# A change to a kernel

A Trainium2 kernel in raw Bass. Each change is traced through the code before it is run; then its result is given, and at the end why.

## The inputs

From the reference program:

~~~python
kernel_name = 'mk_adaln_ffn_d2_seqx_r8_970bf7'
~~~

The reference program's inputs, by name, type and shape:

~~~text
x: float32 [2, 512, 128]
cond_1024: float32 [2, 128]
itok_BxS_2_50255: int32 [2, 512]
L0_cond_weight: float32 [128, 128]
L0_ffn_w1: float32 [512, 128]
L0_ffn_conv_w: float32 [512, 1, 3]
L0_ffn_conv_b: float32 [512]
L0_ffn_w2: float32 [128, 512]
L1_cond_time_maa_k: float32 [128]
L1_cond_time_maa_r: float32 [128]
L1_cond_w_recept: float32 [128, 128]
L1_cond_w_key: float32 [16, 128, 256]
L1_cond_w_value: float32 [16, 256, 128]
L1_ffn_gamma_x: float32 [128]
L1_ffn_gamma_slot: float32 [128]
L1_ffn_slot_embeds: float32 [8, 64, 128]
L1_ffn_w1: float32 [128, 512]
L1_ffn_w2: float32 [512, 128]
~~~

## The kernel

This version passes the check below. Parts that the changes do not touch are left out, as marked.

~~~python
import concourse.bass as bass
from concourse import mybir
from contextlib import ExitStack
def adaln_ffn_depth2_kernel(
    nc: bass.Bass,
    x: bass.AP,
    cond: bass.AP,
    token_ids: bass.AP,
    l0_cond_w: bass.AP,
    l0_w1: bass.AP,
    l0_conv_w: bass.AP,
    l0_conv_b: bass.AP,
# ... lines 13 to 24 left out
):
# ... lines 26 to 31 left out
    X = mybir.AxisListType.X
    P = 128
    B, S, D = x.shape
    H = l0_w1.shape[0]
    E, _, F = w_key.shape
    NS = slot_embeds.shape[0] * slot_embeds.shape[1]
# ... lines 38 to 40 left out
    T = N // P
    TB = S // P
    HC = H // P
    FC = F // P
    JS = NS // P
# ... lines 46 to 51 left out
    NCH = B * HC
# ... lines 53 to 56 left out
    MAGIC = 12582912.0
# ... lines 58 to 61 left out
    with ctx:
        def sb(name, shape, dt=fp32):
            return ctx.enter_context(nc.sbuf_tensor(name, shape, dt))
        def sem(name):
            return ctx.enter_context(nc.semaphore(name))
        x_sb = sb("x_sb", [P, T, D])
        w0 = sb("w0", [P, D])
# ... lines 69 to 74 stand in the diff
        vcols = sb("vcols", [P, HC + 4])
        cb = vcols[:, 0:HC]
        mk, mr, gx, gs = (vcols[:, HC + n:HC + n + 1] for n in range(4))
        ids = sb("ids", [T, P], i32)
        wr = sb("wr", [P, D])
# ... lines 80 to 84 left out
        ident = sb("ident", [P, P])
        ones = sb("ones", [P, P])
# ... lines 87 to 91 left out
        magic = sb("magic", [P, 2])
        neghalf = sb("neghalf", [P, TB])
        ys = sb("ys", [P, 2, B])
        w0sq = sb("w0sq", [P, D])
        dcol = sb("dcol", [P, 2, B])
        ddiag = sb("ddiag", [P, B, P])
        dvec = sb("dvec", [P, B, D])
        xTs = sb("xTs", [P, B, S])
        x1 = sb("x1", [P, T, D])
        xqf = sb("xqf", [P, T, D])
        xqh = sb("xqh", [P, B, S], fp32r)
        xql = sb("xql", [P, B, S], fp32r)
        stat = sb("stat", [P, 12, T])
        beta = sb("beta", [P, 8])
        w1t = sb("w1t", [P, HC, D])
        w2t = sb("w2t", [P, H])
        wq1T = sb("wq1T", [P, H], fp32r)
        wq2T = sb("wq2T", [P, HC, D], bf16)
        conv = sb("conv", [P, 2, S])
# ... lines 111 to 115 left out
        idf = sb("idf", [T, P])
        ecol = sb("ecol", [P, T])
# ... lines 118 to 122 left out
        NP = 4
# ... lines 124 to 133 left out
        hrel = conv
        hsq = sb("hsq", [P, NQ, QUAD, FC, C])
        eoh = perm[:, 0, :]
        eol = perm[:, 1, :]
        gate = sb("gate", [P, B, S])
# ... lines 139 to 144 stand in the diff
        seT = w2t
        seTh = wq1T
        seTl = sb("seTl", [P, NS], fp32r)
        rowsum = sb("rowsum", [P, 3, NL])
        prob = hsq[:, :, :, :, :].rearrange("p q a c n -> p (q a c n)")[:, 0:3 * S].rearrange("p (r n) -> p r n", r=3)
        dispP = wkey[:, :, :].rearrange("p e f -> p (e f)").rearrange("p (b i n) -> p b i n", b=B, i=TB)
# ... lines 151 to 156 left out
        def bank(k):
            return ps[:, 512 * k:512 * k + 512]
        x_in = [sem(f"x_in{b}") for b in range(B)]
        w0_in = sem("w0_in")
        w1_in = sem("w1_in")
# ... lines 162 to 168 left out
        conv_in = sem("conv_in")
# ... lines 170 to 174 left out
        const_ready = sem("const_ready")
        mod_ops = sem("mod_ops")
        dsum_ready = sem("dsum_ready")
        zTl_ready = sem("zTl_ready")
# ... lines 179 to 184 left out
        dcol_ready = sem("dcol_ready")
        dvec_ready = sem("dvec_ready")
        xT0_ready = sem("xT0_ready")
        xTs_ready = sem("xTs_ready")
        modl_ready = sem("modl_ready")
        x1_ready = sem("x1_ready")
        wabs_ready = sem("wabs_ready")
        wsum_ready = sem("wsum_ready")
        beta_ready = sem("beta_ready")
        w1t_ready = sem("w1t_ready")
        w2t_ready = sem("w2t_ready")
        w1T_ready = sem("w1T_ready")
        w2T_ready = sem("w2T_ready")
# ... lines 198 to 203 stand in the diff
        xqh_ready = sem("xqh_ready")
        xql_ready = sem("xql_ready")
        h_ready = sem("h_ready")
        centre_ready = sem("centre_ready")
        taps_done = sem("taps_done")
        g_ready = sem("g_ready")
# ... lines 210 to 227 left out
        id_ops = sem("id_ops")
        ecolT_ready = sem("ecolT_ready")
        ecol_ready = sem("ecol_ready")
# ... lines 231 to 257 left out
        z_ready = sem("z_ready")
# ... lines 259 to 263 left out
        zT_ready = sem("zT_ready")
# ... lines 265 to 270 left out
        dispP_ready = sem("dispP_ready")
        combP_ready = sem("combP_ready")
        slots_ready = sem("slots_ready")
        slotsT_ready = sem("slotsT_ready")
# ... lines 275 to 279 left out
        res_ready = sem("res_ready")
        stored = sem("stored")
        NCONST = 12
# ... lines 283 to 307 stand in the diff
        def is_dispatch(u):
            return u % (JS + TB) < JS
        def n_dispatch(u):
            return JS * (u // (JS + TB)) + min(u % (JS + TB) + 1, JS)
# ... lines 312 to 315 left out
        def _(sp):
# ... lines 317 to 319 left out
            sp.dma_start(w1_sb[:, :, :], l0_w1.rearrange("(c p) d -> p c d", p=P)).then_inc(w1_in, 16)
            sp.dma_start(w2_sb[:, :], l0_w2).then_inc(w2_in, 16)
# ... lines 322 to 333 left out
        def _(pool):
            pool.memset(ones[:, :], 1.0).then_inc(const_ready, 1)
            pool.memset(ident[:, :], 0.0).then_inc(const_ready, 1)
            pool.memset(upper[:, :], 1.0).then_inc(const_ready, 1)
            pool.wait_ge(const_ready, 3)
# ... lines 339 to 350 left out
            pool.iota(iota_s[:, :], pattern=[[1, N]], base=0, channel_multiplier=0,
                      allow_small_or_imprecise_dtypes=True).then_inc(const_ready, 1)
            pool.wait_ge(dcol_ready, 1)
            pool.wait_ge(const_ready, 10)
            pool.tensor_tensor(dcol[:, 1, :], dcol[:, 0, :], neghalf[:, 0:B], ALU.pow).then_inc(drms_ready, 1)
            pool.wait_ge(slot_ready, 1)
            pool.wait_ge(const_ready, NCONST)
            pool.tensor_tensor(diag[:, :, :], ident[:, :].unsqueeze(1).to_broadcast([P, T, P]),
                               route[:, 3, :].unsqueeze(2).to_broadcast([P, T, P]), ALU.mult).then_inc(diag_ready, 1)
# ... lines 360 to 363 left out
            pool.tensor_tensor(rowsum[:, 2, 0:JS], stat[:, 10, 0:JS], neghalf[:, 0:JS], ALU.pow).then_inc(serms, 1)
# ... lines 365 to 368 left out
            for b in range(B):
                c = slice(TB * b, TB * b + TB)
                pool.wait_ge(zsum_ready, TB * (b + 1))
                pool.tensor_scalar(stat[:, 8, c], stat[:, 0, c], 1e-24, None, ALU.max).then_inc(zclip_ready, 1)
                pool.wait_ge(zclip_ready, b + 1)
                pool.tensor_tensor(stat[:, 9, c], stat[:, 8, c], neghalf[:, :], ALU.pow).then_inc(zrms_ready, 1)
        @block.scalar
        def _(act):
# ... lines 377 to 379 left out
            act.dma_start(cw[:, :, :], l0_conv_w.rearrange("(c p) o k -> p c (o k)", p=P)).then_inc(conv_in, 16)
            act.dma_start(vrows[0:HC, :], l0_conv_b.rearrange("(c p) -> c p", p=P)).then_inc(vec_in, 16)
            for n, v in enumerate((maa_k, maa_r, gamma_x, gamma_slot)):
                act.dma_start(vrows[HC + n:HC + n + 1, :], v.rearrange("(o p) -> o p", o=1)).then_inc(vec_in, 16)
# ... lines 384 to 389 stand in the diff
            act.wait_ge(drow_ready, 1)
# ... lines 391 to 396 stand in the diff
                act.wait_ge(xqT_ready, b + 1)
                act.activation(xqh[:, b, :], bank(b), ACT.Copy).then_inc(xqh_ready, 1)
            act.wait_ge(w2T_ready, 1)
            act.activation(wq2T[:, :, :], bank(6).rearrange("p (c d) -> p c d", c=HC), ACT.Identity,
                           bias=magic[:, 1:2]).then_inc(wq2_ready, 1)
            def slot_rows(half):
                act.wait_ge(row_ready, half + 1)
                act.activation(slotrow[:, HALF * half:HALF * half + HALF], bank(7), ACT.Copy)\
                    .then_inc(slotrow_ready, 1)
            def centre_tap(k):
# ... lines 407 to 421 stand in the diff
                if t >= 2:
                    act.wait_ge(hqT_ready, t - 1)
                act.activation(hr2[:, t % 2, :], tail_bank("G", t), ACT.Identity, bias=magic[:, 0:1],
                               scale=stat[:, 5, t:t + 1]).then_inc(hround_ready, 1)
            def take_hidden(t):
# ... lines 427 to 429 left out
                act.activation(hq[:, t % 2, :, :], tail_bank("Q", t).rearrange("p (c n) -> p c n", c=HC),
                               ACT.Identity, bias=magic[:, 1:2]).then_inc(hq_ready, 1)
# ... lines 432 to 435 left out
            def take_xk_hi(t):
                act.wait_ge(xkT_ready, t + 1)
                if t >= 2:
                    act.wait_ge(disp_added, t - 1)
                act.activation(xkh[:, t % 2, :], tail_bank("K", t)[:, 0:P], ACT.Copy).then_inc(xkh_ready, 1)
# ... lines 441 to 445 left out
                    slot_rows(k - 1)
            for s in range(STEPS):
# ... lines 448 to 464 stand in the diff
            act.activation(wrT[:, :], bank(3)[:, 0:D], ACT.Copy).then_inc(wrTs_ready, 1)
            for q in range(NQ):
# ... lines 467 to 471 left out
            act.wait_ge(gam_ready, 2)
            act.activation(seT[:, :], bank(2), ACT.Copy, scale=beta[:, 3:4]).then_inc(seT_ready, 1)
# ... lines 474 to 479 stand in the diff
            def z_squares(b):
                act.wait_ge(zT_ready, b + 1)
                for i in range(TB):
                    t = TB * b + i
                    act.activation(zsq[:, b, P * i:P * i + P], bank(6 + b)[:, P * i:P * i + P], ACT.Square,
                                   accum_out=stat[:, 0, t:t + 1]).then_inc(zsum_ready, 1)
            def take_zn_hi(b):
# ... lines 487 to 495 stand in the diff
                    act.wait_ge(probT_ready, u - 2)
                act.activation(prob[:, u % 3, :], bank(u % 4), ACT.Exp, bias=rowsum[:, 0, u:u + 1],
                               accum_out=rowsum[:, 1, u:u + 1]).then_inc(exp_ready, 1)
            def take_dispP(u):
                b, j = u // (JS + TB), u % (JS + TB)
                act.wait_ge(probT_ready, u + 1)
# ... lines 502 to 507 stand in the diff
                    take_dispP(u - 2)
            for b in range(B):
# ... lines 510 to 514 left out
        def _(dve):
            dve.wait_ge(condT_ready, 1)
            dve.tensor_copy(condT[:, :], bank(6)[:, 0:B]).then_inc(mod_ops, 1)
            dve.wait_ge(mod_ops, 1)
            dve.tensor_scalar(ys[:, 0, :], condT[:, :], IN_SCALE, None, ALU.mult).then_inc(mod_ops, 1)
            dve.wait_ge(mod_ops, 2)
            dve.tensor_tensor(ys[:, 1, :], ys[:, 0, :], ys[:, 0, :], ALU.mult).then_inc(mod_ops, 1)
            dve.wait_ge(w0_in, 16)
            dve.tensor_tensor(w0sq[:, :], w0[:, :], w0[:, :], ALU.mult).then_inc(mod_ops, 1)
            dve.wait_ge(ids_in, 16)
# ... lines 525 to 609 stand in the diff
            dve.wait_ge(se_in, 16)
            for j in range(JS):
                dve.scalar_tensor_tensor(sen[:, j, :], se[:, j, :], 1.0, se[:, j, :], ALU.mult, ALU.mult,
                                         accum_out=stat[:, 11, j:j + 1]).then_inc(sestat, 1) if j == JS - 1 else \
                    dve.scalar_tensor_tensor(sen[:, j, :], se[:, j, :], 1.0, se[:, j, :], ALU.mult, ALU.mult,
                                             accum_out=stat[:, 11, j:j + 1])
            dve.wait_ge(sestat, 1)
            dve.tensor_scalar(stat[:, 10, 0:JS], stat[:, 11, 0:JS], 1e-24, None, ALU.max).then_inc(sestat, 1)
            dve.tensor_copy(xT[:, :, 0:1], condT[:, :].unsqueeze(2)).then_inc(edge_ready, 1)
# ... lines 619 to 634 stand in the diff
                    dve.wait_ge(gT_ready, t + 1)
                    dve.tensor_reduce(stat[:, 4, t:t + 1], tail_bank("G", t), X, ALU.max,
                                      apply_absolute_value=True).then_inc(hstat, 1)
                elif part == 1:
                    dve.wait_ge(hstat, 4 * t + 1)
                    dve.tensor_scalar(stat[:, 7, t:t + 1], stat[:, 4, t:t + 1], 1e-5, 1.0 / 127.0,
                                      ALU.max, ALU.mult).then_inc(hstat, 1)
                else:
                    dve.wait_ge(hstat, 4 * t + 2)
                    dve.reciprocal(stat[:, 5, t:t + 1], stat[:, 7, t:t + 1]).then_inc(hstat, 1)
                    dve.tensor_scalar(stat[:, 6, t:t + 1], stat[:, 7, t:t + 1], beta[:, 5:6], None, ALU.mult)\
                        .then_inc(hstat, 1)
            def one_hot(t):
                dve.wait_ge(const_ready, NCONST)
                dve.wait_ge(disp_added, t - NP + 1)
                dve.tensor_scalar(perm[:, t % NP, :], iota_s[:, :], route[:, 3, t:t + 1], None, ALU.is_equal)\
                    .then_inc(perm_late, 1)
            def residual(t):
                dve.wait_ge(o_ready, t + 1)
                dve.wait_ge(hstat, 4 * t + 4)
                dve.scalar_tensor_tensor(xn[:, t, :], tail_bank("O", t)[:, 0:D], stat[:, 6, t:t + 1], x_sb[:, t, :],
                                         ALU.mult, ALU.add).then_inc(xn_ready, 1)
            def token_shift(q):
# ... lines 658 to 664 left out
                dve.tensor_tensor(dx[:, :], xT[:, b, o:o + 2 * P], cur, ALU.subtract).then_inc(dx_ready, 1)
# ... lines 666 to 672 left out
            def take_xk_lo(t):
                dve.wait_ge(xkh_ready, t + 1)
                dve.tensor_tensor(xkl[:, t % 2, :], tail_bank("K", t)[:, 0:P], xkh[:, t % 2, :], ALU.subtract)\
                    .then_inc(xkl_ready, 1)
            for k in range(HC):
                outer_tap(k, True)
# ... lines 679 to 705 stand in the diff
                        dve.tensor_scalar(sen[:, j, :], se[:, j, :], rowsum[:, 2, j:j + 1], None, ALU.mult)\
                            .then_inc(sen_ready, 1)
            dve.wait_ge(disp_added, T)
            dve.tensor_copy(dispT[:, HALF:N], bank(1)).then_inc(dispV_ready, 1)
            for q in range(NQ):
                dve.wait_ge(hrel_ready, q + 1)
                dve.tensor_tensor(hsq[:, q, :, :, :].rearrange("p a c n -> p (a c n)"), hrel[:, q % 2, :],
                                  bank(4 + q), ALU.mult).then_inc(hsq_ready, 1)
# ... lines 714 to 716 left out
            dve.tensor_tensor(seTl[:, :], seT[:, :], seTh[:, :], ALU.subtract).then_inc(seT_halves, 1)
            for hf in range(NH):
# ... lines 719 to 729 stand in the diff
                                      stat[:, 9, t:t + 1], None, ALU.mult).then_inc(zn_ready, 1)
# ... lines 731 to 742 stand in the diff
                        .then_inc(max_ready, 1)
                if 1 <= u <= NL:
                    v = u - 1
                    dve.wait_ge(exp_ready, v + 1)
                    dve.reciprocal(rowsum[:, 2, v:v + 1], rowsum[:, 1, v:v + 1]).then_inc(den_ready, 1)
                    if is_dispatch(v):
                        dve.wait_ge(den_ready, v + 1)
                        dve.tensor_scalar(prob[:, v % 3, :], prob[:, v % 3, :], rowsum[:, 2, v:v + 1], None,
                                          ALU.mult).then_inc(prob_ready, 1)
                if u >= 2 and not is_dispatch(u - 2):
                    b, i = (u - 2) // (JS + TB), (u - 2) % (JS + TB) - JS
# ... lines 754 to 760 stand in the diff
                dve.wait_ge(down_ready, b + 1)
                dve.tensor_copy(proc[:, b, :, :], bank(6).rearrange("p (j d) -> p j d", j=JS)).then_inc(proc_ready, 1)
                for i in range(TB):
                    t = TB * b + i
                    u = (JS + TB) * b + JS + i
                    dve.wait_ge(mix_ready, t + 1)
                    dve.wait_ge(den_ready, u + 1)
                    dve.scalar_tensor_tensor(res[:, t, :], mix_bank(t), rowsum[:, 2, u:u + 1],
                                             xn[:, t, :], ALU.mult, ALU.add).then_inc(res_ready, 1)
        @block.tensor
        def _(pe):
            mm = nc.tensor.matmul
            turn = nc.tensor.transpose
            pe.wait_ge(const_ready, 6)
            pe.wait_ge(cond_in, 16)
            turn(bank(6)[:, 0:B], crows[:, :], ident[0:B, 0:B]).then_inc(condT_ready, 1)
            for b in range(B):
                pe.wait_ge(x_in[b], 16)
# ... lines 779 to 790 stand in the diff
                    pe.wait_ge(mod_ops, 5)
                for i in range(TB):
# ... lines 793 to 801 stand in the diff
            mm(cnt, upper[:, :], oh, start=True, stop=False)
            for k in range(1, T):
                last = mm(cnt[:, E * k:T * E], onesb[:, :], oh[:, 0:(T - k) * E], start=False, stop=(k == T - 1))
# ... lines 805 to 823 stand in the diff
                last = turn(bank(6)[:, P * c:P * c + P], w2t[:, P * c:P * c + P], ident[:, :])
            last.then_inc(w2T_ready, 1)
            def slot_rows(half):
# ... lines 827 to 829 left out
                mm(bank(7), ones[:, :], diag[:, TB * half:TB * half + TB, :].rearrange("p t n -> p (t n)"),
                   start=True, stop=True).then_inc(row_ready, 1)
            def hidden(k):
                b, c = k // HC, k % HC
# ... lines 834 to 845 stand in the diff
                pe.wait_ge(g_ready, HC * (b + 1))
                if t == 0:
                    pe.wait_ge(slotrow_ready, NH)
                    pe.wait_ge(vcols_ready, 1)
                wait_tail_bank(pe, "G", t)
                for c in range(HC):
                    last = turn(tail_bank("G", t)[:, P * c:P * c + P], g[:, b, c, P * i:P * i + P], ident[:, :])
                last.then_inc(gT_ready, 1)
# ... lines 854 to 872 left out
            def turn_xk(t):
                pe.wait_ge(xk_ready, t // 2 + 1)
                wait_tail_bank(pe, "K", t)
                turn(tail_bank("K", t)[:, 0:P], xk[:, (t // 2) % 2, P * (t % 2):P * (t % 2) + P], ident[:, :])\
                    .then_inc(xkT_ready, 1)
            def dispatch(t):
                pe.wait_ge(perm_ready if t < NP else perm_late, t % NP + 1)
# ... lines 880 to 883 left out
                for half in range(NH):
                    pm = perm[:, t % NP, HALF * half:HALF * half + HALF]
                    last = mm(bank(half), xkl[:, t % 2, :], pm, start=False, stop=(t == T - 1))
                last.then_inc(disp_added, 1)
            for k in range(HC):
                hidden(k)
# ... lines 890 to 899 stand in the diff
                    down0(s - 2)
# ... lines 901 to 908 stand in the diff
            pe.wait_ge(taps_done, 2 * NCH)
            for j in range(JS):
                last = turn(bank(2)[:, P * j:P * j + P], sen[:, j, :], ident[:, :])
            last.then_inc(senT_ready, 1)
            pe.wait_ge(wr_in, 16)
            turn(bank(3)[:, 0:D], wr[:, :], ident[:, :]).then_inc(wrT_ready, 1)
# ... lines 915 to 931 left out
            for b in range(B):
                mm(bank(b), wrT[:, :], xr[:, b, :], start=True, stop=True).then_inc(rlog_ready, 1)
            pe.wait_ge(val_in, 16)
            pe.wait_ge(seT_ready, 1)
            for j in range(J):
                for a in range(EPT):
                    e = EPT * j + a
                    pe.wait_ge(hsq_ready, e // QUAD + 1)
                    eo = bank(2 + j // TB)[C * a:C * a + C, D * (j % TB):D * (j % TB) + D]
                    for c in range(FC):
                        last = mm(eo, hsq[:, e // QUAD, e % QUAD, c, :], wval[:, e, c, :],
                                  start=(c == 0), stop=(c == FC - 1))
                if j % TB == TB - 1:
# ... lines 945 to 963 stand in the diff
                    last = turn(bank(6 + b)[:, P * i:P * i + P], zn[:, TB * b + i, :], ident[:, :])
                last.then_inc(znT_ready, 1)
            def logits(u):
                b, k = u // (JS + TB), u % (JS + TB)
                pe.wait_ge(zTl_ready, b + 1)
# ... lines 969 to 979 left out
                mm(bank(u % 4), wl, mh, start=False, stop=True).then_inc(logit_ready, 1)
            def turn_prob(u):
# ... lines 982 to 984 left out
                if u >= 2:
                    if is_dispatch(u - 2):
                        pe.wait_ge(dispP_ready, n_dispatch(u - 2))
                    else:
                        pe.wait_ge(combP_ready, n_combine(u - 2))
# ... lines 990 to 1004 stand in the diff
                    n = KF * b + k
                    if n >= 4:
                        pe.wait_ge(hT_ready, n - 3)
                    mm(bank(n % 4), v1[:, P * k:P * k + P], slotsT[:, b, :], start=True, stop=True)\
                        .then_inc(up_ready, 1)
            def down1(b):
                pe.wait_ge(hT_ready, KF * (b + 1))
                if b == 0:
                    pe.wait_ge(slotsT_ready, B)
# ... lines 1014 to 1020 left out
            def combine(b):
                pe.wait_ge(proc_ready, b + 1)
                pe.wait_ge(combP_ready, TB * (b + 1))
                for i in range(TB):
                    t = TB * b + i
                    if t >= 3:
                        pe.wait_ge(res_ready, t - 2)
                    for j in range(JS):
                        last = mm(mix_bank(t), combP[:, b, j, P * i:P * i + P], proc[:, b, j, :],
# ... lines 1030 to 1046 stand in the diff
            down1(1)
            combine(1)
_INS = ['x', 'cond_1024', 'itok_BxS_2_50255', 'L0_cond_weight', 'L0_ffn_w1', 'L0_ffn_conv_w', 'L0_ffn_conv_b',
# ... lines 1050 to 1052 left out
def kernel(**inputs):
# ... lines 1054 to 1059 left out
    for name in _INS:
        a = _np.ascontiguousarray(inputs[name])
        arrays[f"in_{name}_dram"] = a
        args.append(nc.dram_tensor(f"in_{name}_dram", a.shape, _mybir.dt.from_np(a.dtype), kind="ExternalInput").ap())
    for i, (shape, dtype) in enumerate(_OUTS):
        dt = _mybir.dt.from_np(_np.dtype(dtype))
        args.append(nc.dram_tensor(f"out_{i}_dram", shape, dt, kind="ExternalOutput").ap())
# ... lines 1067 to 1070 left out
~~~

## The check

Each version is built for the chip and then run in the instruction-level simulator with its race detector on. The run must end, and the outputs must be finite and agree with the reference within bounds. A version can fail by a data race, a semaphore race, a deadlock, NaN or inf, wrong values, a read of memory that it has not written, or a refusal by the build. The simulator fills memory that was never written with NaN and refuses most reads of bytes that still belong to an earlier tile.

## Change 1, to the kernel above

~~~diff
--- before.py
+++ after.py
@@ -69,6 +69,8 @@
         w1_sb = sb("w1_sb", [P, HC, D])
         w2_sb = sb("w2_sb", [P, H])
         cw = sb("cw", [P, HC, 3])
+        cwb = sb("cwb", [P, HC, 3])
+        spare = sb("spare", [P, 2])
         crows = sb("crows", [B, P])
         condT = sb("condT", [P, B])
         vrows = sb("vrows", [HC + 4, P])
@@ -139,6 +141,7 @@
         zraw = x1[:, :, :].rearrange("p t d -> p (t d)")
         zn = xqf
         zsq = xTs
+        conv4 = [conv[:, 0, :], conv[:, 1, :], xTs[:, 0, :], xTs[:, 1, :]]
         zTh = xqh
         zTl = xql
         sen = w1t
@@ -198,6 +201,9 @@
         wq1_ready = sem("wq1_ready")
         wq2_ready = sem("wq2_ready")
         xstat = sem("xstat")
+        xround_act = sem("xround_act")
+        cwb_ready = sem("cwb_ready")
+        table_in = sem("table_in")
         xround = sem("xround")
         xq_ready = sem("xq_ready")
         xqT_ready = sem("xqT_ready")
@@ -283,25 +289,30 @@
         def lag_of_pair(s):
             return (s - 4) // 2 if s >= 4 and s % 2 == 0 and (s - 4) // 2 < PAIRS else None
         STEPS = T + 6
+        def h_bank(k):
+            return bank((2, 3, 0, 1)[k % 4])
         TURNS = []
         for step in range(STEPS):
-            if step < T:
-                TURNS.append(("G", step))
+            if 0 <= step - 5 < T:
+                TURNS.append(("K", step - 5))
             if 0 <= step - 1 < T:
                 TURNS.append(("Q", step - 1))
             if 0 <= step - 2 < T:
                 TURNS.append(("O", step - 2))
             if lag_of_pair(step) is not None:
                 TURNS.append(("N", lag_of_pair(step)))
-            if 0 <= step - 5 < T:
-                TURNS.append(("K", step - 5))
+            if step < T:
+                TURNS.append(("G", step))
         EMPTIED = {"G": hround_ready, "Q": hq_ready, "O": xn_ready, "N": xT_ready, "K": xkl_ready}
+        FOUR = TURNS.index(("G", 4))
+        RING = [4 + n % 4 if n < FOUR else (2, 3, 4, 5, 6, 7)[(n - FOUR) % 6] for n in range(len(TURNS))]
         def tail_bank(kind, n):
-            return bank(4 + TURNS.index((kind, n)) % 4)
+            return bank(RING[TURNS.index((kind, n))])
         def wait_tail_bank(pe, kind, n):
             at = TURNS.index((kind, n))
-            if at >= 4:
-                before, m = TURNS[at - 4]
+            earlier = [m for m in range(at) if RING[m] == RING[at]]
+            if earlier:
+                before, m = TURNS[earlier[-1]]
                 pe.wait_ge(EMPTIED[before], m + 1)
         def mix_bank(t):
             return bank((4, 5, 7)[t % 3])[:, 0:D]
@@ -384,6 +395,8 @@
             act.dma_start(wr[:, :], w_recept).then_inc(wr_in, 16)
             act.dma_start(se[:, :, :], slot_embeds.rearrange("e t d -> (e t) d").rearrange("(j p) d -> p j d", p=P))\
                 .then_inc(se_in, 16)
+            act.wait_ge(const_ready, 1)
+            act.activation(spare[:, 0:1], ones[:, 0:1], ACT.Silu).then_inc(table_in, 1)
             act.wait_ge(xT0_ready, 1)
             act.wait_ge(mod_ops, 2)
             act.activation(xTs[:, 0, :], bank(0), ACT.Copy, scale=ys[:, 0, 0:1]).then_inc(xTs_ready, 1)
@@ -391,6 +404,10 @@
             act.activation(dvec[:, :, :].rearrange("p b d -> p (b d)"), bank(2)[:, 0:B * D], ACT.Copy)\
                 .then_inc(dvec_ready, 1)
             act.wait_ge(const_ready, 9)
+            for t in range(TB, T):
+                act.wait_ge(xstat, 6)
+                act.activation(xqf[:, t, :], x1[:, t, :], ACT.Identity, bias=magic[:, 0:1],
+                               scale=stat[:, 2, t:t + 1]).then_inc(xround_act, 1)
             act.wait_ge(w1T_ready, 1)
             act.activation(wq1T[:, :], bank(5), ACT.Identity, bias=magic[:, 1:2]).then_inc(wq1_ready, 1)
             for b in range(B):
@@ -407,15 +424,15 @@
                 c = k % HC
                 act.wait_ge(h_ready, k + 1)
                 if k == 0:
-                    act.wait_ge(conv_in, 16)
                     act.wait_ge(vcols_ready, 1)
-                if k >= 2:
-                    act.wait_ge(g_ready, k - 1)
-                act.activation(conv[:, k % 2, :], bank(2 + k % 2), ACT.Identity, bias=cb[:, c:c + 1],
-                               scale=cw[:, c, 1:2]).then_inc(centre_ready, 1)
+                    act.wait_ge(cwb_ready, 1)
+                if k >= 4:
+                    act.wait_ge(g_ready, k - 3)
+                act.activation(conv4[k % 4], h_bank(k), ACT.Identity, bias=cb[:, c:c + 1],
+                               scale=cwb[:, c, 1:2]).then_inc(centre_ready, 1)
             def silu(k):
                 act.wait_ge(taps_done, 2 * (k + 1))
-                act.activation(g[:, k // HC, k % HC, :], conv[:, k % 2, :], ACT.Silu).then_inc(g_ready, 1)
+                act.activation(g[:, k // HC, k % HC, :], conv4[k % 4], ACT.Silu).then_inc(g_ready, 1)
             def round_hidden(t):
                 act.wait_ge(gT_ready, t + 1)
                 act.wait_ge(hstat, 4 * t + 3)
@@ -448,17 +465,17 @@
                 k = HC + s
                 if k < NCH:
                     centre_tap(k)
+                if 0 <= s - 5 < T:
+                    take_xk_hi(s - 5)
                 if k <= NCH:
                     silu(k - 1)
-                if s < T:
-                    round_hidden(s)
                 if 0 <= s - 1 < T:
                     take_hidden(s - 1)
                 q = lag_of_pair(s)
                 if q is not None:
                     take_xT(q)
-                if 0 <= s - 5 < T:
-                    take_xk_hi(s - 5)
+                if s < T:
+                    round_hidden(s)
             act.wait_ge(disp_added, T)
             act.activation(dispT[:, 0:HALF], bank(0), ACT.Copy).then_inc(dispA_ready, 1)
             act.wait_ge(wrT_ready, 1)
@@ -474,6 +491,7 @@
             for b in range(B):
                 act.wait_ge(rlog_ready, b + 1)
                 act.activation(gate[:, b, :], bank(b), ACT.Sigmoid).then_inc(gate_ready, 1)
+            act.activation(spare[:, 1:2], ones[:, 0:1], ACT.Exp).then_inc(table_in, 1)
             for hf in range(NH):
                 act.wait_ge(eo_ready, hf + 1)
                 act.activation(eoh[:, HALF * hf:HALF * hf + HALF], bank(2 + hf), ACT.Copy).then_inc(eoh_ready, 1)
@@ -487,9 +505,8 @@
                 act.wait_ge(znT_ready, b + 1)
                 act.activation(zTh[:, b, :], bank(6 + b), ACT.Copy).then_inc(zTh_ready, 1)
             z_squares(0)
+            take_zn_hi(0)
             z_squares(1)
-            take_zn_hi(0)
-            take_zn_hi(1)
             def exponent(u):
                 act.wait_ge(max_ready, u + 1)
                 if u >= 3:
@@ -502,6 +519,8 @@
                 act.activation(dispP[:, b, :, P * j:P * j + P], bank(4 + u % 2).rearrange("p (i n) -> p i n", i=TB),
                                ACT.Copy).then_inc(dispP_ready, 1)
             for u in range(NL + 2):
+                if u == 3:
+                    take_zn_hi(1)
                 if u < NL:
                     exponent(u)
                 if u >= 2 and is_dispatch(u - 2):
@@ -525,85 +544,104 @@
             dve.tensor_scalar(idi[:, 0, :], ids[:, :], E - 1, None, ALU.bitwise_and).then_inc(id_ops, 1)
             dve.wait_ge(id_ops, 1)
             dve.tensor_scalar(idi[:, 1, :], idi[:, 0, :], float(HASH), None, ALU.mult).then_inc(id_ops, 1)
+            dve.wait_ge(dsum_ready, 1)
+            dve.tensor_scalar(dcol[:, 0, :], bank(5)[:, 0:B], 1e-8, None, ALU.add).then_inc(dcol_ready, 1)
             dve.wait_ge(id_ops, 2)
             dve.tensor_scalar(idi[:, 2, :], idi[:, 1, :], E - 1, None, ALU.bitwise_and).then_inc(id_ops, 1)
+            dve.wait_ge(xT0_ready, 2)
+            dve.tensor_scalar(xTs[:, 1, :], bank(1), ys[:, 0, 1:2], None, ALU.mult).then_inc(mod_ops, 1)
             dve.wait_ge(id_ops, 3)
             dve.tensor_copy(idf[:, :], idi[:, 2, :]).then_inc(id_ops, 1)
-            dve.wait_ge(dsum_ready, 1)
-            dve.tensor_scalar(dcol[:, 0, :], bank(5)[:, 0:B], 1e-8, None, ALU.add).then_inc(dcol_ready, 1)
-            dve.wait_ge(xT0_ready, 2)
-            dve.tensor_scalar(xTs[:, 1, :], bank(1), ys[:, 0, 1:2], None, ALU.mult).then_inc(mod_ops, 1)
             dve.wait_ge(const_ready, 7)
-            dve.wait_ge(ecolT_ready, 1)
-            dve.tensor_copy(ecol[:, :], bank(7)[:, 0:T]).then_inc(ecol_ready, 1)
             dve.wait_ge(drms_ready, 1)
             for b in range(B):
                 dve.tensor_scalar(ddiag[:, b, :], ident[:, :], dcol[:, 1, b:b + 1], None, ALU.mult)\
                     .then_inc(ddiag_ready, 1)
+            dve.wait_ge(w1_in, 16)
+            dve.tensor_reduce(beta[:, 0:1], w1_sb[:, :, :].rearrange("p c d -> p (c d)"), X, ALU.add,
+                              apply_absolute_value=True).then_inc(wabs_ready, 1)
+            dve.wait_ge(ecolT_ready, 1)
+            dve.tensor_copy(ecol[:, :], bank(7)[:, 0:T]).then_inc(ecol_ready, 1)
             dve.wait_ge(ecol_ready, 1)
             dve.tensor_tensor(onehot[:, :, :], ecol[:, :].unsqueeze(2).to_broadcast([P, T, E]),
                               iota_e[:, :].unsqueeze(1).to_broadcast([P, T, E]), ALU.is_equal)\
                 .then_inc(onehot_ready, 1)
-            dve.wait_ge(w1_in, 16)
-            dve.tensor_reduce(beta[:, 0:1], w1_sb[:, :, :].rearrange("p c d -> p (c d)"), X, ALU.add,
-                              apply_absolute_value=True).then_inc(wabs_ready, 1)
             dve.wait_ge(w2_in, 16)
             dve.tensor_reduce(beta[:, 1:2], w2_sb[:, :], X, ALU.add, apply_absolute_value=True)\
                 .then_inc(wabs_ready, 1)
+            def demodulate(b):
+                c = slice(TB * b, TB * b + TB)
+                dve.wait_ge(modl_ready, b + 1)
+                dve.wait_ge(dvec_ready, 1)
+                dve.tensor_tensor(x1[:, c, :], bank(3 + b).rearrange("p (t d) -> p t d", t=TB),
+                                  dvec[:, b, :].unsqueeze(1).to_broadcast([P, TB, D]), ALU.mult)\
+                    .then_inc(x1_ready, 1)
+                dve.wait_ge(x1_ready, b + 1)
+                dve.tensor_reduce(stat[:, 0, c], x1[:, c, :], X, ALU.max, apply_absolute_value=True)\
+                    .then_inc(xstat, 1)
+            def scale_of(b, part):
+                c = slice(TB * b, TB * b + TB)
+                if part == 0:
+                    dve.wait_ge(xstat, 3 * b + 1)
+                    dve.tensor_scalar(stat[:, 1, c], stat[:, 0, c], 1e-5, 1.0 / 127.0, ALU.max, ALU.mult)\
+                        .then_inc(xstat, 1)
+                else:
+                    dve.wait_ge(xstat, 3 * b + 2)
+                    dve.reciprocal(stat[:, 2, c], stat[:, 1, c]).then_inc(xstat, 1)
+            def rescale(b):
+                for t in range(TB * b, TB * b + TB):
+                    if b == 0:
+                        dve.wait_ge(xround, t + 1)
+                    else:
+                        dve.wait_ge(xround_act, t - TB + 1)
+                    dve.tensor_scalar(xqf[:, t, :], xqf[:, t, :], MAGIC, stat[:, 1, t:t + 1],
+                                      ALU.subtract, ALU.mult).then_inc(xq_ready, 1)
+            def take_xq_lo(b):
+                dve.wait_ge(xqh_ready, b + 1)
+                dve.tensor_tensor(xql[:, b, :], bank(b), xqh[:, b, :], ALU.subtract).then_inc(xql_ready, 1)
+            demodulate(0)
             dve.wait_ge(count_ready, 1)
             dve.tensor_tensor(picked[:, :, :], bank(7)[:, P:2 * P].rearrange("p (t e) -> p t e", t=T),
                               onehot[:, :, :], ALU.mult).then_inc(route_ops, 1)
+            scale_of(0, 0)
             dve.wait_ge(route_ops, 1)
             dve.tensor_reduce(route[:, 0, :], picked[:, :, :], X, ALU.add).then_inc(route_ops, 1)
+            scale_of(0, 1)
+            dve.wait_ge(xstat, 3)
+            for t in range(TB):
+                dve.tensor_scalar(xqf[:, t, :], x1[:, t, :], stat[:, 2, t:t + 1], MAGIC, ALU.mult, ALU.add)\
+                    .then_inc(xround, 1)
             dve.wait_ge(route_ops, 2)
             dve.tensor_scalar(route[:, 1, :], route[:, 0, :], float(C), NOWHERE, ALU.is_gt, ALU.mult)\
                 .then_inc(route_ops, 1)
             dve.scalar_tensor_tensor(route[:, 2, :], ecol[:, :], float(C), route[:, 0, :], ALU.mult, ALU.add)\
                 .then_inc(route_ops, 1)
+            dve.wait_ge(wsum_ready, 1)
+            dve.tensor_scalar(beta[:, 4:6], bank(6)[:, 0:2], 1.0 / (H * D), 1e-5, ALU.mult, ALU.max)\
+                .then_inc(beta_ready, 1)
+            rescale(0)
             dve.wait_ge(route_ops, 4)
             dve.scalar_tensor_tensor(route[:, 3, :], route[:, 1, :], -1.0, route[:, 2, :], ALU.add, ALU.add)\
                 .then_inc(slot_ready, 1)
-            dve.wait_ge(wsum_ready, 1)
-            dve.tensor_scalar(beta[:, 4:6], bank(6)[:, 0:2], 1.0 / (H * D), 1e-5, ALU.mult, ALU.max)\
-                .then_inc(beta_ready, 1)
             dve.wait_ge(beta_ready, 1)
             dve.reciprocal(beta[:, 6:8], beta[:, 4:6]).then_inc(beta_ready, 1)
+            dve.wait_ge(conv_in, 16)
+            dve.tensor_scalar(cwb[:, :, :], cw[:, :, :], beta[:, 4:5], None, ALU.mult).then_inc(cwb_ready, 1)
             dve.wait_ge(beta_ready, 2)
             w1f = w1_sb[:, :, :].rearrange("p c d -> p (c d)")
             w1tf = w1t[:, :, :].rearrange("p c d -> p (c d)")
             dve.tensor_scalar(w1tf, w1f, beta[:, 6:7], 1.0, ALU.mult, ALU.min).then_inc(w1t_ready, 1)
+            dve.tensor_scalar(w2t[:, :], w2_sb[:, :], beta[:, 7:8], 1.0, ALU.mult, ALU.min).then_inc(w2t_ready, 1)
             dve.wait_ge(w1t_ready, 1)
             dve.tensor_scalar(w1tf, w1tf, -1.0, MAGIC, ALU.max, ALU.add).then_inc(w1t_ready, 1)
-            dve.tensor_scalar(w2t[:, :], w2_sb[:, :], beta[:, 7:8], 1.0, ALU.mult, ALU.min).then_inc(w2t_ready, 1)
+            demodulate(1)
             dve.wait_ge(w2t_ready, 1)
             dve.tensor_scalar(w2t[:, :], w2t[:, :], -1.0, MAGIC, ALU.max, ALU.add).then_inc(w2t_ready, 1)
-            for b in range(B):
-                t0 = TB * b
-                dve.wait_ge(modl_ready, b + 1)
-                dve.wait_ge(dvec_ready, 1)
-                dve.tensor_tensor(x1[:, t0:t0 + TB, :], bank(3 + b).rearrange("p (t d) -> p t d", t=TB),
-                                  dvec[:, b, :].unsqueeze(1).to_broadcast([P, TB, D]), ALU.mult)\
-                    .then_inc(x1_ready, 1)
-                dve.wait_ge(x1_ready, b + 1)
-                c = slice(t0, t0 + TB)
-                dve.tensor_reduce(stat[:, 0, c], x1[:, c, :], X, ALU.max, apply_absolute_value=True)\
-                    .then_inc(xstat, 1)
-                dve.wait_ge(xstat, 4 * b + 1)
-                dve.tensor_scalar(stat[:, 1, c], stat[:, 0, c], 1e-5, 1.0 / 127.0, ALU.max, ALU.mult)\
-                    .then_inc(xstat, 1)
-                dve.wait_ge(xstat, 4 * b + 2)
-                dve.reciprocal(stat[:, 2, c], stat[:, 1, c]).then_inc(xstat, 1)
-                dve.tensor_scalar(stat[:, 3, c], stat[:, 1, c], beta[:, 4:5], None, ALU.mult).then_inc(xstat, 1)
-                dve.wait_ge(xstat, 4 * b + 4)
-                for t in range(t0, t0 + TB):
-                    dve.tensor_scalar(xqf[:, t, :], x1[:, t, :], stat[:, 2, t:t + 1], MAGIC, ALU.mult, ALU.add)\
-                        .then_inc(xround, 1)
-                for t in range(t0, t0 + TB):
-                    dve.wait_ge(xround, t + 1)
-                    dve.tensor_scalar(xqf[:, t, :], xqf[:, t, :], MAGIC, stat[:, 3, t:t + 1],
-                                      ALU.subtract, ALU.mult).then_inc(xq_ready, 1)
-                dve.wait_ge(xqh_ready, b + 1)
-                dve.tensor_tensor(xql[:, b, :], bank(b), xqh[:, b, :], ALU.subtract).then_inc(xql_ready, 1)
+            scale_of(1, 0)
+            scale_of(1, 1)
+            take_xq_lo(0)
+            rescale(1)
+            take_xq_lo(1)
             dve.wait_ge(vecT_ready, 1)
             dve.tensor_copy(vcols[:, :], bank(4)[:, 0:HC + 4]).then_inc(vcols_ready, 1)
             dve.wait_ge(vcols_ready, 1)
@@ -619,16 +657,14 @@
             dve.tensor_scalar(beta[:, 2:3], gx[:, :], float(D) ** 0.5, None, ALU.mult).then_inc(gam_ready, 1)
             dve.tensor_scalar(beta[:, 3:4], gs[:, :], gx[:, :], float(D), ALU.mult, ALU.mult).then_inc(gam_ready, 1)
             def outer_tap(k, first):
-                c = k % HC
-                h = bank(2 + k % 2)
-                cv = conv[:, k % 2, :]
+                c, h, cv = k % HC, h_bank(k), conv4[k % 4]
                 if first:
                     dve.wait_ge(centre_ready, k + 1)
-                    dve.scalar_tensor_tensor(cv[:, 1:S], h[:, 0:S - 1], cw[:, c, 0:1], cv[:, 1:S],
+                    dve.scalar_tensor_tensor(cv[:, 1:S], h[:, 0:S - 1], cwb[:, c, 0:1], cv[:, 1:S],
                                              ALU.mult, ALU.add).then_inc(taps_done, 1)
                 else:
                     dve.wait_ge(taps_done, 2 * k + 1)
-                    dve.scalar_tensor_tensor(cv[:, 0:S - 1], h[:, 1:S], cw[:, c, 2:3], cv[:, 0:S - 1],
+                    dve.scalar_tensor_tensor(cv[:, 0:S - 1], h[:, 1:S], cwb[:, c, 2:3], cv[:, 0:S - 1],
                                              ALU.mult, ALU.add).then_inc(taps_done, 1)
             def hidden_scale(t, part):
                 if part == 0:
@@ -679,27 +715,25 @@
                 outer_tap(k, False)
             for s in range(STEPS):
                 k = HC + s
+                if k < NCH:
+                    outer_tap(k, True)
+                if 0 <= s - 7 < T - NP:
+                    one_hot(s - 7 + NP)
+                if 0 <= s - 5 < T:
+                    take_xk_lo(s - 5)
                 if s < T:
                     hidden_scale(s, 0)
                 if k < NCH:
-                    outer_tap(k, True)
+                    outer_tap(k, False)
                 if s < T:
                     hidden_scale(s, 1)
-                if k < NCH:
-                    outer_tap(k, False)
-                elif 0 <= s - 2 < T:
+                if 0 <= s - 2 < T:
                     residual(s - 2)
                 if s < T:
                     hidden_scale(s, 2)
-                if k < NCH and s >= 2:
-                    residual(s - 2)
                 q = lag_of_pair(s)
                 if q is not None:
                     token_shift(q)
-                if 0 <= s - 5 < T:
-                    take_xk_lo(s - 5)
-                if 0 <= s - 7 < T - NP:
-                    one_hot(s - 7 + NP)
                 if s == 4:
                     dve.wait_ge(serms, 1)
                     for j in range(JS):
@@ -719,11 +753,11 @@
                 dve.wait_ge(eoh_ready, hf + 1)
                 hs = slice(HALF * hf, HALF * hf + HALF)
                 dve.tensor_tensor(eol[:, hs], bank(2 + hf), eoh[:, hs], ALU.subtract).then_inc(eol_ready, 1)
-            for b in range(B):
+            def gated(b):
                 dve.wait_ge(y_ready, b + 1)
                 dve.wait_ge(gate_ready, b + 1)
                 dve.tensor_tensor(zraw[:, S * b:S * b + S], bank(4 + b), gate[:, b, :], ALU.mult).then_inc(z_ready, 1)
-            for b in range(B):
+            def normalise(b):
                 dve.wait_ge(zrms_ready, b + 1)
                 for t in range(TB * b, TB * b + TB):
                     dve.tensor_scalar(zn[:, t, :], bank(6 + b)[:, P * (t % TB):P * (t % TB) + P],
@@ -731,12 +765,18 @@
             def take_zn_lo(b):
                 dve.wait_ge(zTh_ready, b + 1)
                 dve.tensor_tensor(zTl[:, b, :], bank(6 + b), zTh[:, b, :], ALU.subtract).then_inc(zTl_ready, 1)
+            gated(0)
+            normalise(0)
+            gated(1)
             take_zn_lo(0)
-            take_zn_lo(1)
             def take_slots(b):
                 dve.wait_ge(slots_ready, b + 1)
                 dve.tensor_scalar(slotsT[:, b, :], bank(6), beta[:, 2:3], None, ALU.mult).then_inc(slotsT_ready, 1)
             for u in range(NL + 2):
+                if u == 2:
+                    normalise(1)
+                if u == 4:
+                    take_zn_lo(1)
                 if u < NL:
                     dve.wait_ge(logit_ready, u + 1)
                     dve.tensor_reduce(rowsum[:, 0, u:u + 1], bank(u % 4), X, ALU.max, negate=True)\
@@ -754,7 +794,7 @@
                     dve.wait_ge(probT_ready, u - 1)
                     dve.tensor_copy(combP[:, b, :, P * i:P * i + P],
                                     bank(4 + u % 2).rearrange("p (j n) -> p j n", j=JS)).then_inc(combP_ready, 1)
-                if u == JS + TB:
+                if u == JS + TB + TB:
                     take_slots(0)
             take_slots(1)
             for b in range(B):
@@ -779,12 +819,9 @@
                 for i in range(TB):
                     last = turn(bank(b)[:, P * i:P * i + P], x_sb[:, TB * b + i, :], ident[:, :])
                 last.then_inc(xT0_ready, 1)
-                if b == 0:
-                    pe.wait_ge(mod_ops, 4)
-                    mm(bank(5)[:, 0:B], w0sq[:, :], ys[:, 1, :], start=True, stop=True).then_inc(dsum_ready, 1)
-                    pe.wait_ge(id_ops, 4)
-                    turn(bank(7)[:, 0:T], idf[:, :], ident[0:T, 0:T]).then_inc(ecolT_ready, 1)
-            for b in range(B):
+            pe.wait_ge(mod_ops, 4)
+            mm(bank(5)[:, 0:B], w0sq[:, :], ys[:, 1, :], start=True, stop=True).then_inc(dsum_ready, 1)
+            def modulated(b):
                 if b == 0:
                     pe.wait_ge(xTs_ready, 1)
                 else:
@@ -793,9 +830,13 @@
                     last = mm(bank(3 + b)[:, D * i:D * i + D], xTs[:, b, P * i:P * i + P], w0[:, :],
                               start=True, stop=True)
                 last.then_inc(modl_ready, 1)
+            modulated(0)
+            pe.wait_ge(id_ops, 4)
+            turn(bank(7)[:, 0:T], idf[:, :], ident[0:T, 0:T]).then_inc(ecolT_ready, 1)
             pe.wait_ge(ddiag_ready, B)
             mm(bank(2)[:, 0:B * D], ones[:, :], ddiag[:, :, :].rearrange("p b n -> p (b n)"),
                start=True, stop=True).then_inc(drow_ready, 1)
+            modulated(1)
             pe.wait_ge(onehot_ready, 1)
             cnt = bank(7)[:, P:2 * P]
             oh = onehot[:, :, :].rearrange("p t e -> p (t e)")
@@ -805,19 +846,18 @@
             last.then_inc(count_ready, 1)
             pe.wait_ge(wabs_ready, 2)
             mm(bank(6)[:, 0:2], ones[:, :], beta[:, 0:2], start=True, stop=True).then_inc(wsum_ready, 1)
-            pe.wait_ge(w1t_ready, 2)
-            for c in range(HC):
-                last = turn(bank(5)[:, P * c:P * c + P], w1t[:, c, :], ident[:, :])
-            last.then_inc(w1T_ready, 1)
             def turn_xq(b):
                 pe.wait_ge(xq_ready, TB * (b + 1))
                 for i in range(TB):
                     last = turn(bank(b)[:, P * i:P * i + P], xqf[:, TB * b + i, :], ident[:, :])
                 last.then_inc(xqT_ready, 1)
             turn_xq(0)
+            pe.wait_ge(w1t_ready, 2)
+            for c in range(HC):
+                last = turn(bank(5)[:, P * c:P * c + P], w1t[:, c, :], ident[:, :])
+            last.then_inc(w1T_ready, 1)
             turn_xq(1)
             pe.wait_ge(vec_in, 16 * 5)
-            pe.wait_ge(x1_ready, B)
             turn(bank(4)[:, 0:HC + 4], vrows[:, :], ident[0:HC + 4, 0:HC + 4]).then_inc(vecT_ready, 1)
             pe.wait_ge(w2t_ready, 2)
             for c in range(HC):
@@ -834,12 +874,12 @@
                 if k == 0:
                     pe.wait_ge(wq1_ready, 1)
                     pe.wait_ge(dvec_ready, 1)
-                    pe.wait_ge(x1_ready, B)
-                pe.wait_ge(xql_ready, b + 1)
-                if k >= 2:
-                    pe.wait_ge(taps_done, 2 * (k - 1))
-                mm(bank(2 + k % 2), wq1T[:, P * c:P * c + P], xqh[:, b, :], start=True, stop=False)
-                mm(bank(2 + k % 2), wq1T[:, P * c:P * c + P], xql[:, b, :], start=False, stop=True)\
+                    pe.wait_ge(x1_ready, 1)
+                pe.wait_ge(xql_ready, B if k in (2, 3) else b + 1)
+                if k >= 4:
+                    pe.wait_ge(taps_done, 2 * (k - 3))
+                mm(h_bank(k), wq1T[:, P * c:P * c + P], xqh[:, b, :], start=True, stop=False)
+                mm(h_bank(k), wq1T[:, P * c:P * c + P], xql[:, b, :], start=False, stop=True)\
                     .then_inc(h_ready, 1)
             def turn_g(t):
                 b, i = t // TB, t % TB
@@ -890,10 +930,8 @@
                 if k in (1, 2):
                     slot_rows(k - 1)
             for s in range(STEPS):
-                if HC + s < NCH:
-                    hidden(HC + s)
-                if s < T:
-                    turn_g(s)
+                if 0 <= s - 5 < T:
+                    turn_xk(s - 5)
                 if 0 <= s - 1 < T:
                     turn_hq(s - 1)
                 if 0 <= s - 2 < T:
@@ -901,8 +939,10 @@
                 q = lag_of_pair(s)
                 if q is not None:
                     turn_xn(q)
-                if 0 <= s - 5 < T:
-                    turn_xk(s - 5)
+                if s < T:
+                    turn_g(s)
+                if HC + s < NCH:
+                    hidden(HC + s)
                 if 0 <= s - 6 < T:
                     dispatch(s - 6)
             pe.wait_ge(sen_ready, JS)
@@ -945,19 +985,21 @@
                     last.then_inc(eo_ready, 1)
             pe.wait_ge(permT_ready, J)
             pe.wait_ge(hsq_ready, NQ)
+            def turn_zraw(b):
+                pe.wait_ge(z_ready, b + 1)
+                for i in range(TB):
+                    o = S * b + P * i
+                    last = turn(bank(6 + b)[:, P * i:P * i + P], zraw[:, o:o + P], ident[:, :])
+                last.then_inc(zT_ready, 1)
             for b in range(B):
                 for j in range(J):
                     pe.wait_ge(eol_ready, j // TB + 1)
                     w = permT[:, j, S * b:S * b + S]
                     mm(bank(4 + b), eoh[:, D * j:D * j + D], w, start=(j == 0), stop=False)
                     last = mm(bank(4 + b), eol[:, D * j:D * j + D], w, start=False, stop=(j == J - 1))
+                    if b == 1 and j == 2:
+                        turn_zraw(0)
                 last.then_inc(y_ready, 1)
-            for b in range(B):
-                pe.wait_ge(z_ready, b + 1)
-                for i in range(TB):
-                    o = S * b + P * i
-                    last = turn(bank(6 + b)[:, P * i:P * i + P], zraw[:, o:o + P], ident[:, :])
-                last.then_inc(zT_ready, 1)
             def turn_z(b):
                 pe.wait_ge(zn_ready, TB * (b + 1))
                 for i in range(TB):
@@ -990,15 +1032,16 @@
                 for i in range(4):
                     last = turn(bank(4 + u % 2)[:, P * i:P * i + P], prob[:, u % 3, P * i:P * i + P], ident[:, :])
                 last.then_inc(probT_ready, 1)
-            def slots(b):
-                pe.wait_ge(dispP_ready, JS * (b + 1))
-                if b == 0:
-                    pe.wait_ge(zTl_ready, B)
-                else:
-                    pe.wait_ge(slotsT_ready, b)
-                for i in range(TB):
-                    last = mm(bank(6), zn[:, TB * b + i, :], dispP[:, b, i, :], start=(i == 0), stop=(i == TB - 1))
-                last.then_inc(slots_ready, 1)
+            def slots(b, i):
+                if i == 0:
+                    pe.wait_ge(dispP_ready, JS * (b + 1))
+                    if b == 0:
+                        pe.wait_ge(zTl_ready, B)
+                    else:
+                        pe.wait_ge(slotsT_ready, b)
+                last = mm(bank(6), zn[:, TB * b + i, :], dispP[:, b, i, :], start=(i == 0), stop=(i == TB - 1))
+                if i == TB - 1:
+                    last.then_inc(slots_ready, 1)
             def up1(b):
                 pe.wait_ge(slotsT_ready, b + 1)
                 for k in range(KF):
@@ -1030,17 +1073,20 @@
                                   start=(j == 0), stop=(j == JS - 1))
                     last.then_inc(mix_ready, 1)
             turn_z(0)
-            turn_z(1)
+            turn_zraw(1)
             pe.wait_ge(v_in, 32)
             for u in range(NL + 2):
                 if u < NL:
                     logits(u)
                 if u >= 2:
                     turn_prob(u - 2)
-                if u == JS + TB - 1:
-                    slots(0)
+                if u == 2:
+                    turn_z(1)
+                if JS + TB <= u < JS + TB + TB:
+                    slots(0, u - JS - TB)
             up1(0)
-            slots(1)
+            for i in range(TB):
+                slots(1, i)
             up1(1)
             down1(0)
             combine(0)
~~~

### Trace

**Step 1. Inventory, in the diff's order.**
- New SBUF tensors `cwb` and `spare`; `conv4` lists two rows of `conv` and two of `xTs`.
- New semaphores `xround_act`, `cwb_ready`, `table_in`.
- `h_bank` maps hidden chunks to banks 2, 3, 0, 1. `TURNS` is reordered to K, Q, O, N, G. `RING` gives banks 4 to 7 before `("G", 4)`, then 2 to 7.
- ScalarE: a dummy Silu; rounding of tiles TB..T-1 after `xstat` 6; `centre_tap`/`silu` through `conv4`, `h_bank`, `cwb`; step body reordered; a dummy Exp; `take_zn_hi(1)` moved to u == 3.
- VectorE: front end split into `demodulate`, `scale_of`, `rescale`, `take_xq_lo`; `stat[:, 3]` is dropped and beta moves into `cwb`; taps, step body and z phase reordered.
- TensorE: `modulated` split, `turn_xq(0)` before the w1 turns, `x1_ready` waits altered, hidden waits widened to four banks, step body reordered, `turn_zraw` and `turn_z(1)` moved, `slots` cut into pieces.

**Step 2. Sizes.** `bank(5)` holds HC blocks of P columns and is copied whole into `wq1T`, so HC = 4. The slices `xTs[:, 0]` and `xTs[:, 1]` fit B = 2, so NCH = 8. TB = 4 and T = 8. The new tensors add 12 and 2 fp32 per partition, which is small.

**Step 3. Does the `xstat` count still fit?** `demodulate(0)` gives 1, `scale_of(0,0)` waits 1 and gives 2, `scale_of(0,1)` waits 2 and gives 3. Batch 1 gives 4, 5, 6 with waits 4 and 5. ScalarE's `act.wait_ge(xstat, 6)` covers `stat[:, 2]` and `x1` of batch 1. VectorE reaches 6 needing only `dvec_ready` from ScalarE, and that copy stands before the wait. No cycle here.

**Step 4. Front end across engines.** The early `dve.wait_ge(dsum_ready, 1)` needs PE's `mod_ops` 4, given by the four VectorE operations before it. `modulated(0)` needs `xTs_ready` 1; `ddiag_ready` B needs the pool's `drms_ready`, which needs `dcol_ready`. `take_xq_lo(0)` needs `xqh_ready` 1. ScalarE gives that after `xround_act`, `w1T_ready` and `xqT_ready` 1, and PE reaches both turns without `xq_ready` 8. The front end proceeds.

**Step 5. Does `cwb` carry the right scale, and is it written?** `dve.wait_ge(conv_in, 16)` covers `cw`, and the earlier `beta_ready` 1 covers `beta[:, 4:5]`. ScalarE waits on `cwb_ready` 1, and VectorE's taps stand behind `centre_ready`. All three taps use `cwb` and the bias is unscaled, so the product equals the old one.

**Step 6. Bank reuse for hidden chunks.** Chunk 1 uses bank 3, freed by `x1_ready` 1. Chunks 2 and 3 use banks 0 and 1 and wait `xql_ready` B, after both readers. Chunk 4 returns to bank 2 after `taps_done` 2, chunk 7 to bank 1 after `taps_done` 8. The vector transpose into bank 4 lost its `x1_ready` wait, but `turn_xq(1)` before it waits for `xq_ready` 8, which follows `demodulate(1)`. These hold.

**Step 7. `xTs` as conv rows.** Chunk 2 writes `xTs[:, 0]` after `h_ready` 3. The Trainium skill's TensorE page says matmuls complete in program order, so `modulated(0)` has finished reading by then. Row 1 closes the same way.

**Step 8. Prologue of the step loop.** PE issues `hidden(0)` to `hidden(3)`, so `h_ready` reaches 4. ScalarE's prologue is partly left out, but the loop calls `silu(k - 1)` with k = HC + s, so s = 0 performs `silu(3)`. The prologue therefore covers chunks 0 to 2 of `silu`, leaving `g_ready` = 3. This also agrees with the end: s = 4 performs `silu(7)`, reaching exactly 8, the value `turn_g(4)` waits for.

**Step 9. Trip s = 0 by hand.** Can the reordered PE body feed ScalarE?
- PE: the K, Q, O and N branches are empty. `turn_g(0)` comes first and begins with `pe.wait_ge(g_ready, HC * (b + 1))`, with b = 0, so 4. Only after it stands `if HC + s < NCH: hidden(HC + s)`, that is `hidden(4)`, which would give `h_ready` 5.
- ScalarE: k = 4 < 8, so `centre_tap(4)` comes first with `act.wait_ge(h_ready, k + 1)`, that is 5. `silu(3)`, the one that brings `g_ready` to 4, stands after it.
- VectorE: `outer_tap(4, True)` waits for `centre_ready` 5, also stuck.

PE waits at `g_ready` 3 of 4 for `silu(3)`. ScalarE waits at `h_ready` 4 of 5 for `hidden(4)`, queued behind PE's wait. ScalarE's own queue is strict FIFO by the Trainium skill's PSUM page, and a PE wait for `turn_g(0)` is passed before the later matmul is issued. The reorder window pulls only weight loads ahead, never matmuls.

**Step 10. Could another increment break the ring?** The only printed increment of `h_ready` is the second matmul of `hidden`, one per chunk, and of `g_ready` the Silu activation. In the old order `hidden(HC + s)` stood before `turn_g(s)`, so `centre_tap(4)` was fed and `silu(3)` followed. The diff moved `hidden` behind `turn_g` on PE but kept `centre_tap` ahead of `silu` on ScalarE. Nothing printed closes this cycle.

**Step 11. Remaining places, briefly.** In `RING`, G4 first enters bank 2 with no ring wait, yet it waits for `g_ready` 8, after all taps; K0 in bank 3 follows it. G1 now takes bank 6, and `g_ready` 4 follows the `wq2` activation on ScalarE. Dispatch into banks 0 and 1 at s = 6 follows `take_xk_lo(0)`, past every tap. In the z phase, `turn_zraw(0)` inside the b = 1 product needs `gated(0)`, fed by the first `y_ready`. None of these comes before trip 0.

**Step 12. Weighing.** The cycle of step 9 depends on no timing: both waits are unconditional at s = 0. The earlier phases order their accesses and counts. The forecast is that the run stops in the first trip of the step loop, with TensorE on `g_ready` and ScalarE on `h_ready`.

Verdict before the run: it deadlocks (chance of passing: 3 in 100).

### Result

The version deadlocked.

~~~text
DeadlockException: Deadlock detected!
simulate(): machine quiescent with 21 timeline(s) still parked — deadlock:
  core 0 I-105: parked on SemWait { wait: SyncWait { sync_type: semaphore, id: 204, ant_name: Some("zsum_ready"), wait_mode: sem_ge_imm, wait_value: Some(4), wait_reg: None }, receive_overhead_ns: 35 }
  core 0 I-170: parked on SemWait { wait: SyncWait { sync_type: semaphore, id: 151, ant_name: Some("h_ready"), wait_mode: sem_ge_imm, wait_value: Some(5), wait_reg: None }, receive_overhead_ns: 4 }
  core 0 I-519: parked on SemWait { wait: SyncWait { sync_type: semaphore, id: 152, ant_name: Some("centre_ready"), wait_mode: sem_ge_imm, wait_value: Some(5), wait_reg: None }, receive_overhead_ns: 7 }
[cut]
~~~

## Trying a fix

Steps 9 and 10 already found this fault. The message shows its ScalarE side, `h_ready` 5, and VectorE's wait for `centre_ready` 5; the rest is cut. TensorE must issue `hidden(4)` before `turn_g(0)`, so that moved pair of lines alone goes back.

~~~diff
--- before.py
+++ after.py
@@ -940,8 +940,8 @@
                 if q is not None:
                     turn_xn(q)
+                if HC + s < NCH:
+                    hidden(HC + s)
                 if s < T:
                     turn_g(s)
-                if HC + s < NCH:
-                    hidden(HC + s)
                 if 0 <= s - 6 < T:
                     dispatch(s - 6)
~~~

`hidden(4)` needs only `xql_ready` 2 and `taps_done` 2, so `h_ready` reaches 5, `centre_tap(4)` runs and `silu(3)` brings `g_ready` to 4. In trips 1 to 3 everything ahead of `hidden` rests on work of earlier trips. The tail turns keep the order of `TURNS`, and the four hidden banks stay apart from 4 to 7 until `G` 4. The remaining risk is a race in the z phase or a left-out line that the deadlock hid. Chance of passing: 86 in 100.

The patched version passed the check.

The run confirms that `hidden` ahead of `turn_g` ends the deadlock; the patched version was not run on a chip. It is a cure, and gives up only the change's placing of `hidden` behind `turn_g`. "TensorE must issue `hidden(4)` before `turn_g(0)`" is too strong: `silu(k - 1)` ahead of `centre_tap(k)` on ScalarE would open the cycle as well. What stands ahead of `hidden` in trips 1 to 3 was partly guessed, since `turn_hq` and `down0` are left out.

## Why change 1 failed

An engine passes its waits in the order of its queue, so the sole source of a count may not stand behind a wait that only work queued after the consumer's wait for that count can satisfy. Before the change `hidden(HC + s)` headed TensorE's trip, and that order protected `centre_tap` ahead of `silu` on ScalarE. A chip would hang too (not run): the Trainium skill's PSUM page gives matmuls in program order and a strict FIFO for ScalarE, so neither queue passes its wait.

The trace in hindsight. Steps 9 and 10 decided it, and they hold. Step 3 is incomplete where it says "needing only `dvec_ready` from ScalarE": `demodulate(0)` needs `modl_ready` 1, and `modulated(0)` waits for `xTs_ready` 1, also from ScalarE. Both stand before ScalarE's wait for `xstat` 6, so its conclusion stands. Step 8 inferred the left-out prologue of ScalarE from `silu(k - 1)`; the result fits it. What step 11 says of the ring of banks and the z phase is borne out for the simulator by the patched version, which keeps those lines, not for the chip.

To carry over. When calls inside a software-pipelined step are reordered on one engine, trace the first trips on every engine and check that no producer now stands behind a wait that can be satisfied only, directly or through other engines, by work queued after its consumer's wait for that producer. A wait that the consumer has satisfied earlier in its own queue is harmless.
